# A change to a kernel

A Trainium2 kernel in Tile. Each change is traced through the code before it is run; then its result is given, and at the end why.

## The inputs

From the reference program:

~~~python
kernel_name = 'mk_xattn_ffn_d2_seqx_r4_0d2c97'
~~~

The reference program's inputs, by name, type and shape:

~~~text
x: float32 [4, 512, 256]
ctx_768: float32 [4, 1601, 192]
mask_BxS_bf1: bool [4, 512]
mask_BxS2_bf1: bool [4, 1601]
L0_xattn_Wq: float32 [256, 256]
L0_xattn_bq: float32 [256]
L0_xattn_Wk: float32 [192, 256]
L0_xattn_bk: float32 [256]
L0_xattn_Wv: float32 [192, 256]
L0_xattn_bv: float32 [256]
L0_xattn_Wo: float32 [256, 256]
L0_xattn_bo: float32 [256]
L0_ffn_Wg: float32 [256, 8]
L0_ffn_W11: float32 [8, 256, 512]
L0_ffn_W12: float32 [8, 256, 512]
L0_ffn_W2: float32 [8, 512, 256]
L1_xattn_Wq: float32 [256, 128]
L1_xattn_Wk: float32 [192, 128]
L1_xattn_Wv: float32 [192, 256]
L1_xattn_W_film_in: float32 [256, 512]
L1_xattn_b_film_in: float32 [512]
L1_xattn_W_film_out: float32 [256, 512]
L1_xattn_b_film_out: float32 [512]
L1_xattn_g_norm_in: float32 [256]
L1_xattn_b_norm_in: float32 [256]
L1_xattn_g_norm_out: float32 [256]
L1_xattn_b_norm_out: float32 [256]
L1_xattn_g_ffn: float32 [256]
L1_xattn_b_ffn: float32 [256]
L1_xattn_W1: float32 [256, 1024]
L1_xattn_b1: float32 [1024]
L1_xattn_W2: float32 [1024, 256]
L1_xattn_b2: float32 [256]
L1_xattn_log_dt: float32 [256]
L1_xattn_A_re: float32 [256, 64]
L1_xattn_A_im: float32 [256, 64]
L1_xattn_C_re: float32 [256, 64]
L1_xattn_C_im: float32 [256, 64]
L1_xattn_D_skip: float32 [256]
L1_xattn_mod_gate: float32 []
L1_ffn_Wq: float32 [16, 64, 256]
L1_ffn_Wk: float32 [16, 64, 256]
L1_ffn_Wv: float32 [8, 64, 256]
L1_ffn_Ws: float32 [16, 8, 256]
L1_ffn_Wd: float32 [16, 8, 256]
L1_ffn_Wo: float32 [8, 256, 64]
~~~

## The kernel

This version passes the check below. Parts that the changes do not touch are left out, as marked.

~~~python
import math
from contextlib import ExitStack
import numpy as np
import concourse.bass as bass
import concourse.tile as tile
from concourse import mybir
from concourse.masks import make_identity
from concourse._compat import with_exitstack
F32 = mybir.dt.float32
I32 = mybir.dt.int32
U8 = mybir.dt.uint8
AF = mybir.ActivationFunctionType
ALU = mybir.AluOpType
AX = mybir.AxisListType
PSUM = bass.MemoryType.PSUM
P = 128
B, S, C = 4, 512, 256
NT = B * S // P
QT = S // P
G, CKV = 1601, 192
NG = (G + P - 1) // P
GL = G - (NG - 1) * P
NKV = [(n * 512, min(512, G - n * 512)) for n in range((G + 511) // 512)]
EPS = 1e-5
AH, AD, AG = 16, 16, 4
CLAMP = 10000.0
FE, FI = 8, 512
XH, XD, TOPK = 4, 32, 32
XSCALE = 1.0 / math.sqrt(XD)
BIG = float(2.0**100)
TAKEN = -3.0e38
HID = 4 * C
NS = 64
SH, SD, SE = 16, 64, 8
TWO_PI = 2.0 * math.pi
PI_IN = 3.1415925
MAGIC = 12582912.0
# ... lines 38 to 40 left out
def load_attention(nc, a, wp, ident):
    w = {}
    w["wq"] = wp.tile([P, 2, 512], F32, name="wq")
    nc.sync.dma_start(w["wq"], a["a_wq"].rearrange("(k p) m -> p k m", p=P))
    w["bq"] = wp.tile([P, AG], F32, name="bq")
    nc.sync.dma_start(w["bq"], a["a_bq"])
    for n, width in (("wk", 512), ("wv", C)):
        w[n + "0"] = wp.tile([P, width], F32, name=n + "0", tag=n + "0")
        nc.sync.dma_start(w[n + "0"], a["a_" + n][0:P, :])
        w[n + "1"] = wp.tile([CKV - P + 1, width], F32, name=n + "1", tag=n + "1")
        nc.sync.dma_start(w[n + "1"], a["a_" + n][P:, :])
    w["wo"] = wp.tile([P, AG, C], F32, name="wo")
    nc.sync.dma_start(w["wo"], a["a_wo"].rearrange("(k p) m -> p k m", p=P))
    return w
def load_context(nc, a, pool, b):
    c0 = pool.tile([P, G], F32, name="c0", tag="c0")
    nc.sync.dma_start(c0, a["ctxT"][b, 0:P, :])
    c1 = pool.tile([CKV - P + 1, G], F32, name="c1", tag="c1")
    nc.sync.dma_start(c1[: CKV - P], a["ctxT"][b, P:CKV, :])
    nc.gpsimd.memset(c1[CKV - P :], 1.0)
    return c0, c1
def attend(nc, tc, a, xr, ident, ones, evac, normalized, flag):
    NU = 26
    LEAD = 34
    with ExitStack() as st:
        wp = st.enter_context(tc.tile_pool(name="a_w", bufs=1))
        p1 = st.enter_context(tc.tile_pool(name="a_1", bufs=1))
        p2 = st.enter_context(tc.tile_pool(name="a_2", bufs=2))
        p3 = st.enter_context(tc.tile_pool(name="a_3", bufs=3))
        ps_s = st.enter_context(tc.tile_pool(name="a_s", bufs=3, space=PSUM))
        ps_t = st.enter_context(tc.tile_pool(name="a_t", bufs=3, space=PSUM))
        ps_a = st.enter_context(tc.tile_pool(name="a_a", bufs=1, space=PSUM))
        ps_p = st.enter_context(tc.tile_pool(name="a_p", bufs=1, space=PSUM))
# ... lines 74 to 76 left out
        spread = wp.tile([4, P], F32, name="spread")
# ... lines 78 to 80 left out
        nms = [p1.tile([P, QT, P], F32, name=f"nm{i}", tag=f"nm{i}") for i in range(2)]
        for t in nms:
            nc.gpsimd.memset(t, 0.0)
        mx = p1.tile([P, B * AG, QT, 4, 4], F32, name="mx")
        sums = p1.tile([P, B * AG, 16], F32, name="sums")
        acc = ps_a.tile([P, S], F32, name="acc")
        nc.vector.memset(acc, 0.0)
        xnT, vs, kTs, qTs, qms, oNs, ous = {}, {}, {}, {}, {}, {}, {}
        def queries_in(b):
            xn = normalized([xr[b * QT + i] for i in range(QT)])
            xnT[b] = p2.tile([P, 2, S], F32, name="xnT", tag="xnT")
            for k in range(2):
                tp = ps_p.tile([P, QT, P], F32, name="tp", tag="pj")
                for i, s in enumerate(xn):
                    nc.tensor.transpose(tp[:, i, :], s[:, k * P : (k + 1) * P], ident)
                evac(xnT[b][:, k, :], tp.rearrange("p a b -> p (a b)"))
        def values(b, c):
            c0, c1 = ctx_sb[b]
            if c == 0:
                vs[b] = p2.tile([P, NG, AH, AD + 1], F32, name="v", tag="v")
                nc.gpsimd.memset(vs[b][:, :, :, AD : AD + 1], 1.0)
            v = vs[b]
            pv = ps_p.tile([P, 2, C], F32, name="pv", tag="pj")
            for i in range(min(2, NG - c)):
                wd = P if c + i < NG - 1 else GL
                cols = slice((c + i) * P, (c + i) * P + wd)
                nc.tensor.matmul(pv[:wd, i, :], c0[:, cols], w["wv0"], start=True, stop=False)
                nc.tensor.matmul(pv[:wd, i, :], c1[:, cols], w["wv1"], start=False, stop=True)
            if c + 1 < NG:
                evac(v[:, c : c + 2, :, 0:AD], pv.rearrange("p c (h d) -> p c h d", d=AD))
            else:
                evac(v[:GL, c, :, 0:AD], pv[:GL, 0, :].rearrange("p (h d) -> p h d", d=AD))
        def keys(gi, n):
            b, g = divmod(gi, AG)
            c0, c1 = ctx_sb[b]
            if n == 0:
                kTs[gi] = p3.tile([P, G], F32, name="kT", tag="kT")
            o, wd = NKV[n]
            cols = slice(g * P, (g + 1) * P)
            pk = ps_p.tile([P, 512], F32, name="pk", tag="pj")
            nc.tensor.matmul(pk[:, :wd], w["wk0"][:, cols], c0[:, o : o + wd], start=True, stop=False)
            nc.tensor.matmul(pk[:, :wd], w["wk1"][:, cols], c1[:, o : o + wd], start=False, stop=True)
            evac(kTs[gi][:, o : o + wd], pk[:, :wd])
        def queries(gi):
            b, g = divmod(gi, AG)
            pq = ps_p.tile([P, S], F32, name="pq", tag="pj")
            for k in range(2):
                nc.tensor.matmul(
                    pq, w["wq"][:, k, g * P : (g + 1) * P], xnT[b][:, k, :], start=(k == 0), stop=(k == 1)
                )
            qTs[gi] = p3.tile([P, S], F32, name="qT", tag="qT")
            nc.vector.tensor_scalar(qTs[gi], pq, w["bq"][:, g : g + 1], AD**-0.5, ALU.add, ALU.mult)
        def projections(gi):
            b, g = divmod(gi, AG)
            todo = []
            if g == 0:
                todo.append(lambda: queries_in(b))
            todo.append(lambda: queries(gi))
            todo += [lambda n=n: keys(gi, n) for n in range(len(NKV))]
            todo += [lambda c=c: values(b, c) for c in range(0, NG, 2) if g == min(1, c // 6)]
            return todo
        def maxima_mm(gi, u, pair):
            for j in (2 * pair, 2 * pair + 1):
                rows = slice(32 * j, 32 * j + AD)
                pss = ps_s.tile([P, 512], F32, name="pss", tag="pss")
                if u < 12:
                    qt, n = divmod(u, 3)
                    o, wd = NKV[n]
                    nc.tensor.matmul(
                        pss[:, :wd], qTs[gi][rows, qt * P : (qt + 1) * P], kTs[gi][rows, o : o + wd],
                        start=True, stop=True,
                    )
                    nc.vector.tensor_reduce(mx[:, gi, qt, j, n : n + 1], pss[:, :wd], AX.X, ALU.max)
                else:
                    o, wd = NKV[3]
                    for qt in range(QT):
                        nc.tensor.matmul(
                            pss[:, qt * wd : (qt + 1) * wd], qTs[gi][rows, qt * P : (qt + 1) * P],
                            kTs[gi][rows, o : o + wd], start=True, stop=True,
                        )
                    nc.vector.tensor_reduce(
                        mx[:, gi, :, j, 3], pss[:, : QT * wd].rearrange("p (q w) -> p q w", q=QT), AX.X, ALU.max
                    )
                yield
        def row_max(gi):
            nc.vector.tensor_reduce(
                nms[gi % 2].rearrange("p q (j r) -> p q j r", r=32)[:, :, :, AD], mx[:, gi], AX.X, ALU.max, negate=True
            )
        def shifted(gi):
            tp = ps_p.tile([P, QT, P], F32, name="tp", tag="pj")
            for qt in range(QT):
                nc.tensor.transpose(tp[:, qt, :], nms[gi % 2][:, qt, :], ident)
            qms[gi] = p2.tile([P, S], F32, name="qm", tag="qm")
            nc.vector.tensor_tensor(qms[gi], tp.rearrange("p a b -> p (a b)"), qTs[gi], ALU.add)
        def weights_mm(gi, c, pair, pT):
            wd = P if c < NG - 1 else GL
            for j in (2 * pair, 2 * pair + 1):
                rows = slice(32 * j, 32 * j + AD + 1)
                pst = ps_t.tile([P, S], F32, name="pst", tag="pst")
                nc.tensor.matmul(
                    pst[:wd, :], kTs[gi][rows, c * P : c * P + wd], qms[gi][rows, :], start=True, stop=True
                )
                nc.scalar.activation(pT[:wd, j, :], pst[:wd, :], AF.Exp)
                yield
        def gather(gi, c, pT):
            b, g = divmod(gi, AG)
            wd = P if c < NG - 1 else GL
            for j in range(4):
                nc.tensor.matmul(
                    acc[32 * j : 32 * j + AD + 1, :], vs[b][:wd, c, AG * g + j, :], pT[:wd, j, :],
                    start=(c == 0), stop=(c == NG - 1), tile_position=(0, 32 * j),
                )
        def taken(gi):
            ou = p2.tile([P, S], F32, name="ou", tag="ou")
            nc.scalar.copy(ou, acc)
            nc.sync.dma_start(sums[:, gi, :], ou.rearrange("(j r) q -> j r q", r=32)[:, AD, :])
            rs = p2.tile([P, 16], F32, name="rs", tag="rs")
            nc.vector.reciprocal(rs, sums[:, gi, :])
            r4 = p2.tile([4, S], F32, name="r4", tag="r4")
            nc.sync.dma_start(r4, rs)
            ous[gi] = (ou, r4)
        def scaled(gi):
            b, g = divmod(gi, AG)
            ou, r4 = ous.pop(gi)
            if g == 0:
                oNs[b] = p2.tile([P, AG, S], F32, name="oN", tag="oN")
            bc = ps_p.tile([P, S], F32, name="bc", tag="pj")
            nc.tensor.matmul(bc, spread, r4, start=True, stop=True)
            nc.vector.tensor_tensor(oNs[b][:, g, :], bc, ou, ALU.mult)
        def output(b, qt):
            po = ps_p.tile([P, C], F32, name="po", tag="pj")
            for g in range(AG):
                nc.tensor.matmul(
                    po, oNs[b][:, g, qt * P : (qt + 1) * P], w["wo"][:, g, :], start=(g == 0), stop=(g == AG - 1)
                )
            nc.vector.tensor_tensor(xr[b * QT + qt], po, xr[b * QT + qt], ALU.add)
        def s_unit(s):
            gi, i = divmod(s, NU)
            return maxima_mm(gi, i // 2, 1 - i % 2) if gi < B * AG else iter(())
        for f in projections(0) + projections(1):
            f()
        todo = []
        for s in range(0, LEAD, 2):
            x, y = s_unit(s), s_unit(s + 1)
            for _ in range(2):
                next(x), next(y)
            if s + 2 == NU:
                row_max(0)
            if s + 2 == NU + 4:
                shifted(0)
        late = {}
        def at(t, f):
            late.setdefault(t, []).append(f)
        pTs = {}
        n_slots = B * AG * NU
        for t in range(n_slots + 26):
            gi, i = divmod(t, NU)
            c, pair = divmod(i, 2)
            if i == 2 and gi + 2 < B * AG:
                if gi % AG == 0 and gi // AG + 1 < B:
                    ctx_sb[gi // AG + 1] = load_context(nc, a, p2, gi // AG + 1)
                todo += projections(gi + 2)
            if gi < B * AG:
                if pair == 0:
                    pTs[gi, c] = p3.tile([P, 4, S], F32, name="pT", tag="pT")
                x, y = weights_mm(gi, c, pair, pTs[gi, c]), s_unit(t + LEAD)
                for _ in range(2):
                    next(x), next(y, None)
            s = t + LEAD + 1
            if s % NU == 0 and s // NU <= B * AG:
                done = s // NU - 1
                row_max(done)
                at(t + 4, lambda done=done: shifted(done))
            if pair == 0 and t >= 4:
                g2, i2 = divmod(t - 4, NU)
                if g2 < B * AG:
                    gather(g2, i2 // 2, pTs.pop((g2, i2 // 2)))
                    if i2 // 2 == NG - 1:
                        taken(g2)
                        at(t + 11, lambda g2=g2: scaled(g2))
                        if g2 % AG == AG - 1:
                            for qt in range(QT):
                                at(t + 13 + 2 * qt, lambda b=g2 // AG, qt=qt: output(b, qt))
            for f in late.pop(t, ()):
                f()
            if todo and pair == 1:
                todo.pop(0)()
        assert not todo and not late
        m = p1.tile([P, B * AG * QT * 4], F32, name="m")
        nc.vector.tensor_reduce(m, mx.rearrange("p g q j n -> p (g q j) n"), AX.X, ALU.max)
        low = p1.tile([P, B * AG * QT * 4], F32, name="low")
        nc.vector.tensor_scalar(low, m, CLAMP, None, ALU.is_le)
        cnt = p1.tile([P, 2], F32, name="cnt")
        nc.vector.scalar_tensor_tensor(low, m, 104.0 - CLAMP, low, ALU.is_ge, ALU.mult, accum_out=cnt[:, 0:1])
        one = p1.tile([P, B * AG * 16], F32, name="one")
        nc.vector.tensor_scalar(one, sums.rearrange("p g c -> p (g c)"), 0.5, None, ALU.is_ge)
        nc.vector.tensor_reduce(cnt[:, 1:2], one, AX.X, ALU.add)
        pn = ps_p.tile([P, 2], F32, name="pn", tag="pj")
# ... lines 279 to 281 left out
def attend_any(nc, tc, a, xr, ident, ones, evac, normalized, to_channels):
    with ExitStack() as st:
        wp = st.enter_context(tc.tile_pool(name="g_w", bufs=1))
        p1 = st.enter_context(tc.tile_pool(name="g_1", bufs=1))
        p2 = st.enter_context(tc.tile_pool(name="g_2", bufs=2))
        ps_2 = st.enter_context(tc.tile_pool(name="g_p2", bufs=2, space=PSUM))
        ps_1 = st.enter_context(tc.tile_pool(name="g_p1", bufs=1, space=PSUM))
# ... lines 289 to 291 left out
        even = wp.tile([P, 2], F32, name="even")
        nc.gpsimd.memset(even, 1.0 / G)
        pick = wp.tile([P, 4, P], F32, name="pick")
        for j in range(4):
            nc.vector.tensor_copy(pick[:, j, :], ident[:, 32 * j + AD : 32 * j + AD + 1].to_broadcast([P, P]))
        spread = wp.tile([P, P], F32, name="spread")
# ... lines 298 to 301 left out
        oN = [p1.tile([P, AG, S], F32, name=f"oN{b}", tag=f"oN{b}") for b in range(B)]
        uni = p1.tile([P, B, AG], F32, name="uni")
        nans = p1.tile([P, B * AG, QT * 4 * len(NKV)], F32, name="nans")
        nm = p1.tile([P, QT, P], F32, name="nm")
        nc.gpsimd.memset(nm, 0.0)
        acc = ps_1.tile([P, S], F32, name="acc")
        nc.vector.memset(acc, 0.0)
        ua = ps_1.tile([P, 2], F32, name="ua")
        nc.vector.memset(ua, 0.0)
        for b in range(B):
            c0, c1 = load_context(nc, a, p1, b)
            xnT = p1.tile([P, 2, S], F32, name="xnT", tag="xnT")
            to_channels(xnT, normalized([xr[b * QT + i] for i in range(QT)]), ps_2, "pj")
            v = p1.tile([P, NG, AH, AD + 1], F32, name="v", tag="v")
            nc.gpsimd.memset(v[:, :, :, AD : AD + 1], 1.0)
            for c in range(NG):
                wd = P if c < NG - 1 else GL
                cols = slice(c * P, c * P + wd)
                pv = ps_2.tile([P, C], F32, name="pv", tag="pj")
# ... lines 321 to 323 left out
            for g in range(AG):
                gi = b * AG + g
                cols = slice(g * P, (g + 1) * P)
                kT = p2.tile([P, G], F32, name="kT", tag="kT")
                for o, wd in NKV:
                    pk = ps_2.tile([P, 512], F32, name="pk", tag="pj")
# ... lines 330 to 332 left out
                pq = ps_2.tile([P, S], F32, name="pq", tag="pj")
                for k in range(2):
                    nc.tensor.matmul(pq, w["wq"][:, k, cols], xnT[:, k, :], start=(k == 0), stop=(k == 1))
                qT = p2.tile([P, S], F32, name="qT", tag="qT")
                nc.vector.tensor_scalar(qT, pq, w["bq"][:, g : g + 1], AD**-0.5, ALU.add, ALU.mult)
                mx = p2.tile([P, QT, 4, 4], F32, name="mx", tag="mx")
                for qt in range(QT):
                    for j in range(4):
                        rows = slice(32 * j, 32 * j + AD)
                        for n, (o, wd) in enumerate(NKV):
                            pss = ps_2.tile([P, 512], F32, name="pss", tag="pss")
# ... lines 344 to 346 left out
                            sc = p2.tile([P, 512], F32, name="sc", tag="sc")
                            nc.vector.tensor_copy(sc[:, :wd], pss[:, :wd])
                            nc.vector.tensor_reduce(mx[:, qt, j, n : n + 1], sc[:, :wd], AX.X, ALU.max)
                            junk = p2.tile([P, 512], F32, name="junk", tag="junk")
# ... lines 351 to 355 left out
                neg = p2.tile([P, QT, 4], F32, name="neg", tag="neg")
# ... lines 357 to 360 left out
                tp = ps_2.tile([P, QT, P], F32, name="tp", tag="pj")
                for qt in range(QT):
                    nc.tensor.transpose(tp[:, qt, :], nm[:, qt, :], ident)
                nmT = p2.tile([P, S], F32, name="nmT", tag="nmT")
                nc.vector.tensor_copy(nmT, tp.rearrange("p a b -> p (a b)"))
                shift = p1.tile([P, 4, S], F32, name="shift", tag="shift")
                for j in range(4):
                    pb = ps_2.tile([P, S], F32, name="pb", tag="pj")
                    nc.tensor.matmul(pb, pick[:, j, :], nmT, start=True, stop=True)
                    nc.vector.tensor_copy(shift[:, j, :], pb)
                for c in range(NG):
                    wd = P if c < NG - 1 else GL
                    pT = p2.tile([P, 4, S], F32, name="pT", tag="pT")
                    for j in range(4):
                        rows = slice(32 * j, 32 * j + AD)
                        pst = ps_2.tile([P, S], F32, name="pst", tag="pss")
# ... lines 377 to 392 left out
                ou = p2.tile([P, S], F32, name="ou", tag="ou")
                nc.scalar.copy(ou, acc)
                pb = ps_2.tile([P, S], F32, name="pb", tag="pj")
# ... lines 396 to 398 left out
        nan1 = p1.tile([P, 1], F32, name="nan1")
        nc.vector.tensor_reduce(nan1, nans.rearrange("p g c -> p (g c)"), AX.X, ALU.add)
        pn = ps_2.tile([P, 1], F32, name="pn", tag="pj")
        nc.tensor.matmul(pn, ones, nan1, start=True, stop=True)
        anynan = p1.tile([P, 1], I32, name="anynan")
        nc.vector.tensor_scalar(anynan, pn, 0.5, None, ALU.is_gt)
        for b in range(B):
# ... lines 406 to 408 left out
            for qt in range(QT):
                po = ps_2.tile([P, C], F32, name="po", tag="pj")
# ... lines 411 to 416 left out
def kernel_body(ctx: ExitStack, tc: tile.TileContext, a: dict, out: bass.AP):
    nc = tc.nc
    const = ctx.enter_context(tc.tile_pool(name="const", bufs=1))
    small = ctx.enter_context(tc.tile_pool(name="small", bufs=3))
    lnp = ctx.enter_context(tc.tile_pool(name="lnp", bufs=5))
    ident = const.tile([P, P], F32, name="ident")
    make_identity(nc, ident)
    ones = const.tile([P, P], F32, name="ones")
    nc.gpsimd.memset(ones, 1.0)
    nhalf = const.tile([P, 4], F32, name="nhalf")
    nc.gpsimd.memset(nhalf, -0.5)
    rev_i = const.tile([P, 8], I32, name="rev_i")
    nc.gpsimd.iota(rev_i, pattern=[[-1, 8]], base=8, channel_multiplier=0)
    rev = const.tile([P, 8], F32, name="rev")
    nc.vector.tensor_copy(rev, rev_i)
    xr = []
    for t in range(NT):
        x_t = const.tile([P, C], F32, name=f"xr{t}", tag=f"xr{t}")
# ... lines 435 to 437 left out
    def evac(dst, src):
        flip[0] ^= 1
        if flip[0]:
            nc.scalar.copy(dst, src)
        else:
            nc.vector.tensor_copy(dst, src)
    def ln_stats(srcs):
        n = len(srcs)
        st = small.tile([P, 4, 6], F32, name="ln_st", tag="ln_st")
        mv = small.tile([P, 4, 2], F32, name="ln_mv", tag="ln_mv")
        for i, s in enumerate(srcs):
            nc.vector.bn_stats(st[:, i, :], s)
            nc.vector.bn_aggr(mv[:, i, :], st[:, i, :])
        ve = small.tile([P, 4], F32, name="ln_ve", tag="ln_ve")
        nc.vector.tensor_scalar(ve[:, :n], mv[:, :n, 1], EPS, None, ALU.add)
        rs = small.tile([P, 4], F32, name="ln_rs", tag="ln_rs")
        nc.gpsimd.tensor_tensor(rs[:, :n], ve[:, :n], nhalf[:, :n], ALU.pow)
        return mv, rs
    def normalize(dsts, srcs):
        mv, rs = ln_stats(srcs)
        for i, (d, s) in enumerate(zip(dsts, srcs)):
            nc.vector.tensor_scalar(d, s, mv[:, i, 0:1], rs[:, i : i + 1], ALU.subtract, ALU.mult)
    def normalized(srcs):
        got = [lnp.tile([P, C], F32, name="ln_x", tag="ln_x") for _ in srcs]
        normalize(got, srcs)
        return got
    def to_channels(dst, srcs, psum, tag):
        for k in range(2):
            tp = psum.tile([P, 4, P], F32, name="tp", tag=tag)
            for i, s in enumerate(srcs):
                nc.tensor.transpose(tp[:, i, :], s[:, k * P : (k + 1) * P], ident)
            evac(dst[:, k, :], tp.rearrange("p a b -> p (a b)"))
    def top2_mask(pool, src, n, tag):
        def wide(v):
            return v.unsqueeze(2).to_broadcast([P, n, 8])
        rev_w = rev.unsqueeze(1).to_broadcast([P, n, 8])
        mask = pool.tile([P, n, 8], F32, name=f"{tag}_mask", tag=f"{tag}_mask")
        cur = src
        for k in range(2):
            top = pool.tile([P, n], F32, name=f"{tag}_top", tag=f"{tag}_top")
            nc.vector.tensor_reduce(top, cur, AX.X, ALU.max)
            t = pool.tile([P, n, 8], F32, name=f"{tag}_t", tag=f"{tag}_t")
            nc.vector.tensor_tensor(t, cur, wide(top), ALU.is_equal)
            nc.vector.tensor_tensor(t, t, rev_w, ALU.mult)
            first = pool.tile([P, n], F32, name=f"{tag}_first", tag=f"{tag}_first")
            nc.vector.tensor_reduce(first, t, AX.X, ALU.max)
            if k == 0:
                nc.vector.tensor_tensor(mask, t, wide(first), ALU.is_equal)
                rest = pool.tile([P, n, 8], F32, name=f"{tag}_rest", tag=f"{tag}_rest")
# ... lines 487 to 492 left out
    flag = const.tile([1, 1], I32, name="flag")
# ... lines 494 to 498 left out
    keep = mid.enter_context(tc.tile_pool(name="keep", bufs=1))
    kT4 = keep.tile([P, 4, C], F32, name="kT4")
    with ExitStack() as st:
        p1 = st.enter_context(tc.tile_pool(name="f_1", bufs=1))
        p2 = st.enter_context(tc.tile_pool(name="f_2", bufs=2))
        p3 = st.enter_context(tc.tile_pool(name="f_3", bufs=3))
        ps_h = st.enter_context(tc.tile_pool(name="f_h", bufs=2, space=PSUM))
        ps_1 = st.enter_context(tc.tile_pool(name="f_ps", bufs=1, space=PSUM))
        def load_expert(e):
            w11 = p2.tile([P, 2, FI], F32, name="w11", tag="w11")
            nc.sync.dma_start(w11, a["f_w11"][e].rearrange("(k p) i -> p k i", p=P))
            w12 = p2.tile([P, 2, FI], F32, name="w12", tag="w12")
            nc.sync.dma_start(w12, a["f_w12"][e].rearrange("(k p) i -> p k i", p=P))
            w2 = p2.tile([P, 4, C], F32, name="w2", tag="w2")
            nc.sync.dma_start(w2, a["f_w2"][e].rearrange("(k p) o -> p k o", p=P))
            return w11, w12, w2
        wg = p1.tile([P, 2, FE], F32, name="wg")
        nc.sync.dma_start(wg, a["f_wg"].rearrange("(k p) e -> p k e", p=P))
        xnT = [p1.tile([P, 2, S], F32, name=f"fx{b}", tag=f"fx{b}") for b in range(B)]
        pg = ps_1.tile([P, NT, FE], F32, name="pg", tag="pg")
# ... lines 519 to 526 left out
        sm = p1.tile([P, NT, FE], F32, name="sm")
        gm = p1.tile([P, NT], F32, name="gm")
        def wide(v):
            return v.unsqueeze(2).to_broadcast([P, NT, FE])
# ... lines 531 to 543 left out
        def s4_tile(name):
            return p1.tile([P, C], F32, name=name, tag=name)
        def twice(name, src):
            t = s4_tile(name)
            nc.gpsimd.dma_start(t[0:NS], src)
            nc.gpsimd.dma_start(t[NS:P], src)
            return t
# ... lines 551 to 608 left out
        u = p1.tile([P, C, 4], F32, name="u")
# ... lines 610 to 627 left out
        quarter = p1.tile([P, 1], F32, name="quarter")
        nc.gpsimd.memset(quarter[0:NS], 0.25)
        nc.gpsimd.memset(quarter[NS:P], 0.0)
        angle0 = p1.tile([P, 1], F32, name="angle0")
        ts(angle0, quarter, TWO_PI, None, ALU.mult)
        fmax = p1.tile([P, 1], F32, name="fmax")
        ts(fmax, quarter, 0.4999997, None, ALU.add)
        fmin = p1.tile([P, 1], F32, name="fmin")
        ts(fmin, quarter, -0.4999997, None, ALU.add)
        step_i = p1.tile([P, P], I32, name="step_i")
        nc.gpsimd.iota(step_i, pattern=[[1, P]], base=0, channel_multiplier=0)
        step = p1.tile([P, P], F32, name="step")
        nc.vector.tensor_copy(step, step_i)
        DB = C // FE
        def s4_block(i):
            ch = slice(i * DB, (i + 1) * DB)
            step_w = step.unsqueeze(1).to_broadcast([P, DB, P])
            v = p1.tile([P, DB, P], F32, name="s_v", tag="s_v")
            nc.gpsimd.tensor_tensor(v, ph[:, ch].unsqueeze(2).to_broadcast([P, DB, P]), step_w, ALU.mult)
            w = p2.tile([P, DB, P], F32, name="s_w", tag="s_w")
# ... lines 648 to 652 left out
            m = p1.tile([P, DB, P], F32, name="s_m", tag="s_m")
# ... lines 654 to 656 left out
            pk = ps_1.tile([P, DB, 4], F32, name="pk", tag="pk")
# ... lines 658 to 661 left out
        for e in range(FE):
# ... lines 663 to 665 left out
            for b in range(B):
                hT = p2.tile([P, 4, S], F32, name="hT", tag="hT")
                for i in range(4):
                    cols = slice(i * P, (i + 1) * P)
                    pa = ps_h.tile([P, S], F32, name="pa", tag="pa")
                    pb = ps_h.tile([P, S], F32, name="pb", tag="pb")
# ... lines 672 to 675 left out
                    sg = p3.tile([P, S], F32, name="sg", tag="sg")
                    nc.scalar.activation(sg, pa, AF.Silu)
                    nc.vector.tensor_tensor(hT[:, i, :], pb, sg, ALU.mult)
                for qt in range(QT):
                    t = b * QT + qt
                    po = ps_h.tile([P, 4, P], F32, name="po", tag="po")
# ... lines 682 to 686 left out
    keep2 = mid.enter_context(tc.tile_pool(name="keep2", bufs=1))
    xl = [keep2.tile([P, QT, C], F32, name=f"xl{b}", tag=f"xl{b}") for b in range(B)]
    ctT = [keep2.tile([P, 2, S], F32, name=f"ctT{b}", tag=f"ctT{b}") for b in range(B)]
    with ExitStack() as st:
        wp = st.enter_context(tc.tile_pool(name="x_w", bufs=1))
        p1 = st.enter_context(tc.tile_pool(name="x_1", bufs=1))
        p2 = st.enter_context(tc.tile_pool(name="x_2", bufs=2))
        ps_sc = st.enter_context(tc.tile_pool(name="x_sc", bufs=3, space=PSUM))
        ps_2 = st.enter_context(tc.tile_pool(name="x_ps2", bufs=2, space=PSUM))
        ps_1 = st.enter_context(tc.tile_pool(name="x_ps1", bufs=1, space=PSUM))
        def load_ctx2(b):
            c0 = p1.tile([P, G], F32, name="c0", tag="c0")
            nc.sync.dma_start(c0, a["ctxT"][b, 0:P, :])
            c1 = p1.tile([CKV - P, G], F32, name="c1", tag="c1")
            nc.sync.dma_start(c1, a["ctxT"][b, P:CKV, :])
            return c0, c1
        wq = wp.tile([P, 2, 2, P], F32, name="xwq")
        nc.sync.dma_start(wq, a["x_wq"].rearrange("(k p) (c m) -> p k c m", p=P, c=2))
        wk0 = wp.tile([P, 2, P], F32, name="xwk0")
        nc.sync.dma_start(wk0, a["x_wk"][0:P, :].rearrange("p (c m) -> p c m", c=2))
        wk1 = wp.tile([CKV - P, 2, P], F32, name="xwk1")
        nc.sync.dma_start(wk1, a["x_wk"][P:, :].rearrange("p (c m) -> p c m", c=2))
        wv0 = wp.tile([P, C], F32, name="xwv0")
        nc.sync.dma_start(wv0, a["x_wv"][0:P, :])
        wv1 = wp.tile([CKV - P, C], F32, name="xwv1")
        nc.sync.dma_start(wv1, a["x_wv"][P:, :])
        tmask = wp.tile([P, NT], U8, name="tmask")
        nc.sync.dma_start(tmask, a["tmask"])
        tm4 = wp.tile([P, NT], F32, name="tm4")
        nc.vector.tensor_scalar(tm4, tmask, 1.0 / XH, None, ALU.mult)
        nxt = load_ctx2(0)
        for b in range(B):
# ... lines 719 to 722 left out
            xlT = p2.tile([P, 2, S], F32, name="xlT", tag="xlT")
            to_channels(xlT, [xl[b][:, i, :] for i in range(QT)], ps_2, "am")
            mrow = p1.tile([P, G], U8, name="mrow", tag="mrow")
            qT = p2.tile([P, 2, S], F32, name="xqT", tag="xqT")
            kT = p1.tile([P, 2, G], F32, name="xkT", tag="xkT")
            for c in range(2):
                pq = ps_2.tile([P, 512], F32, name="pq", tag="mm")
# ... lines 730 to 732 left out
                for o, w in NKV:
                    pk = ps_2.tile([P, 512], F32, name="pk", tag="mm")
# ... lines 735 to 742 left out
            v = p1.tile([P, NG, C], F32, name="xv", tag="xv")
            for c in range(0, NG, 2):
                pv = ps_2.tile([P, 2, C], F32, name="pv", tag="mm")
# ... lines 746 to 754 left out
            for qt in range(QT):
                t = b * QT + qt
                es, dgs = [], []
                for h in range(XH):
                    rows = slice(64 * (h % 2), 64 * (h % 2) + XD + 1)
                    sc = p2.tile([P, G], F32, name="sc", tag="sc")
                    for o, w in NKV:
                        pss = ps_sc.tile([P, 512], F32, name="pss", tag="pss")
# ... lines 763 to 767 left out
                    top = small.tile([P, TOPK], F32, name="top", tag="top")
                    left = p2.tile([P, G], F32, name="left", tag="left")
# ... lines 770 to 775 left out
                    nb = small.tile([P, 1], F32, name="nb", tag="nb")
                    nc.vector.tensor_scalar(nb, top[:, 0:1], -XSCALE, None, ALU.mult)
                    et = small.tile([P, TOPK], F32, name="et", tag="et")
                    ssum = small.tile([P, 1], F32, name="ssum", tag="ssum")
                    nc.scalar.activation(et, top, AF.Exp, bias=nb, scale=XSCALE, accum_out=ssum)
                    rs = small.tile([P, 1], F32, name="xrs", tag="xrs")
                    nc.vector.reciprocal(rs, ssum)
                    dg = p1.tile([P, P], F32, name="dg", tag="dg", bufs=6)
                    nc.vector.tensor_scalar(dg, ident, rs, tm4[:, t : t + 1], ALU.mult, ALU.mult)
                    ex = p1.tile([P, G], F32, name="ex", tag="ex", bufs=5)
# ... lines 786 to 790 left out
                amT = p2.tile([P, NG, P], F32, name="amT", tag="amT")
                for c in range(0, NG, 4):
                    pm = ps_2.tile([P, 4, P], F32, name="pm", tag="am")
# ... lines 794 to 804 left out
                pc = ps_1.tile([P, 2, P], F32, name="pc", tag="pc")
# ... lines 806 to 812 left out
    with ExitStack() as st:
        wp = st.enter_context(tc.tile_pool(name="y_w", bufs=1))
        p1 = st.enter_context(tc.tile_pool(name="y_1", bufs=1))
        p2 = st.enter_context(tc.tile_pool(name="y_2", bufs=2))
        ps_a = st.enter_context(tc.tile_pool(name="y_a", bufs=6, space=PSUM))
        ps_t = st.enter_context(tc.tile_pool(name="y_t", bufs=2, space=PSUM))
        fwd = wp.tile([P, 4, 1024], F32, name="fwd")
        nc.sync.dma_start(fwd, a["dft"].rearrange("(k p) f -> p k f", p=P))
        wfi = wp.tile([P, 2, 2 * C], F32, name="wfi")
        nc.sync.dma_start(wfi, a["x_wfi"].rearrange("(k p) m -> p k m", p=P))
        wfo = wp.tile([P, 2, 2 * C], F32, name="wfo")
        nc.sync.dma_start(wfo, a["x_wfo"].rearrange("(k p) m -> p k m", p=P))
        bfi = wp.tile([1, 2 * C], F32, name="bfi")
        nc.sync.dma_start(bfi, a["x_bfi"])
        bfo = wp.tile([1, 2 * C], F32, name="bfo")
        nc.sync.dma_start(bfo, a["x_bfo"])
        b2 = wp.tile([1, C], F32, name="b2")
        nc.sync.dma_start(b2, a["x_b2"])
        gate = wp.tile([P, 1], F32, name="gate")
        nc.sync.dma_start(gate, a["x_gate"].to_broadcast([P, 1]))
        row = {}
        for name in ("gi", "bi", "go", "bo", "dskip"):
            row[name] = wp.tile([P, C], F32, name=f"row_{name}", tag=f"row_{name}")
            nc.sync.dma_start(row[name], a[f"x_{name}"].to_broadcast([P, C]))
        inv = wp.tile([P, 8, S], F32, name="inv")
        nc.sync.dma_start(inv, a["idft"].rearrange("(k p) t -> p k t", p=P))
        gf = wp.tile([P, 2], F32, name="gf")
        nc.sync.dma_start(gf, a["x_gf"])
        bf = wp.tile([P, 2], F32, name="bf")
        nc.sync.dma_start(bf, a["x_bf"])
        b1 = wp.tile([P, HID // P], F32, name="b1")
        nc.sync.dma_start(b1, a["x_b1"])
        w1 = wp.tile([P, 2, HID], F32, name="w1")
        nc.sync.dma_start(w1, a["x_w1"].rearrange("(k p) m -> p k m", p=P))
        w2 = wp.tile([P, HID // P, C], F32, name="xw2")
        nc.sync.dma_start(w2, a["x_w2"].rearrange("(k p) m -> p k m", p=P))
        kad = wp.tile([P, 4, 2, C], F32, name="kad")
        kbb = wp.tile([P, 4, C], F32, name="kbb")
        for f in range(4):
            px = ps_a.tile([P, 2, C], F32, name="px", tag="pa")
# ... lines 853 to 862 left out
        def over(r):
            return r.unsqueeze(1).to_broadcast([P, QT, C])
        for b in range(B):
            film = []
            for n, (w, bias) in enumerate(((wfi, bfi), (wfo, bfo))):
                fs = p1.tile([P, QT, C], F32, name=f"fs{n}", tag=f"fs{n}")
                fh = p1.tile([P, QT, C], F32, name=f"fh{n}", tag=f"fh{n}")
                for qt in range(QT):
                    pf = ps_a.tile([P, 2 * C], F32, name="pf", tag="pa")
# ... lines 872 to 877 left out
            xin = p2.tile([P, QT, C], F32, name="xin", tag="xin")
            normalize([xin[:, i, :] for i in range(QT)], [xl[b][:, i, :] for i in range(QT)])
            nc.vector.tensor_tensor(xin, xin, over(row["gi"]), ALU.mult)
# ... lines 881 to 883 left out
            yf = p1.tile([P, 8, C], F32, name="yf", tag="yf")
            for f in range(4):
                px = ps_a.tile([P, 2, C], F32, name="px", tag="pa")
# ... lines 887 to 892 left out
                m1 = p2.tile([P, 2, C], F32, name="m1", tag="m1")
                nc.vector.tensor_tensor(m1, px, kad[:, f, :, :], ALU.mult)
                m2 = p2.tile([P, 2, C], F32, name="m2", tag="m2")
# ... lines 896 to 898 left out
            xt = p1.tile([P, QT, C], F32, name="xt", tag="xt")
            nc.gpsimd.tensor_tensor(xin, xin, over(row["dskip"]), ALU.mult)
            for qt in range(QT):
                py = ps_a.tile([P, C], F32, name="py", tag="pa")
# ... lines 903 to 909 left out
            hT = p1.tile([P, 2, S], F32, name="yhT", tag="yhT")
            for k in range(2):
                tp = ps_t.tile([P, 4, P], F32, name="tp", tag="tp")
# ... lines 913 to 917 left out
            h1 = p1.tile([P, HID // P, S], F32, name="h1", tag="h1")
            for m in range(HID // P):
                ph1 = ps_a.tile([P, S], F32, name="ph1", tag="pa")
# ... lines 921 to 923 left out
            for qt in range(QT):
                po = ps_a.tile([P, C], F32, name="po", tag="pa")
# ... lines 926 to 929 left out
            yo = p1.tile([P, QT, C], F32, name="yo", tag="yo")
# ... lines 931 to 936 left out
    with ExitStack() as st:
        wp = st.enter_context(tc.tile_pool(name="d_w", bufs=1))
        p1 = st.enter_context(tc.tile_pool(name="d_1", bufs=1))
        p2 = st.enter_context(tc.tile_pool(name="d_2", bufs=2))
        p3 = st.enter_context(tc.tile_pool(name="d_3", bufs=4))
        ps_m = st.enter_context(tc.tile_pool(name="d_m", bufs=2, space=PSUM))
        ps_s = st.enter_context(tc.tile_pool(name="d_s", bufs=2, space=PSUM))
        ps_t = st.enter_context(tc.tile_pool(name="d_t", bufs=2, space=PSUM))
        ps_v = st.enter_context(tc.tile_pool(name="d_v", bufs=2, space=PSUM))
        def load_w(name, key, k, m):
            t = wp.tile([P, k, m], F32, name=name, tag=name)
            nc.sync.dma_start(t, a[key].rearrange("(k p) m -> p k m", p=P))
            return t
# ... lines 950 to 954 left out
        NH = SH * SD // P
        for b in range(B):
            xnT = p2.tile([P, 2, S], F32, name="dxT", tag="dxT")
            to_channels(xnT, normalized([xr[b * QT + i] for i in range(QT)]), ps_t, "tp")
            gv = p1.tile([P, QT * SH, SE], F32, name="gv", tag="gv")
            go = p1.tile([P, QT * SH, SE], F32, name="go", tag="go")
            pj = p1.tile([P, QT, SE, SD], F32, name="pj", tag="pj")
            for qt in range(QT):
                cols = slice(qt * P, (qt + 1) * P)
                pg = ps_m.tile([P, 2, SH, SE], F32, name="pg", tag="mm")
# ... lines 965 to 970 left out
                pp = ps_m.tile([P, SE * SD], F32, name="pp", tag="mm")
# ... lines 972 to 978 left out
            qT = p1.tile([P, NH, S], F32, name="dqT", tag="dqT")
            kT = p1.tile([P, NH, S], F32, name="dkT", tag="dkT")
            for m in range(NH):
                cols = slice(m * P, (m + 1) * P)
                pq = ps_m.tile([P, S], F32, name="pq", tag="mm")
# ... lines 984 to 986 left out
                pk = ps_m.tile([P, S], F32, name="pk", tag="mm")
# ... lines 988 to 990 left out
            v = p1.tile([P, QT, SH, SD], F32, name="dv", tag="dv")
            for qt in range(QT):
                for e in range(SE):
# ... lines 994 to 997 left out
                    else:
                        tmp = p3.tile([P, SH, SD], F32, name="tmp", tag="tmp")
                        nc.vector.tensor_tensor(tmp, m_w, p_w, ALU.mult)
                        nc.gpsimd.tensor_tensor(v[:, qt, :, :], v[:, qt, :, :], tmp, ALU.add)
            for it in range(QT):
                t = b * QT + it
                ao = p2.tile([P, SH, SD], F32, name="ao", tag="ao")
                for half in range(2):
                    pav = ps_v.tile([P, 8, SD], F32, name="pav", tag="pav")
                    sums = small.tile([P, 8], F32, name="sums", tag="sums")
                    for j in range(8):
                        h = half * 8 + j
                        rows = slice(64 * (h % 2), 64 * (h % 2) + SD)
                        pss = ps_s.tile([P, S], F32, name="pss", tag="pss")
# ... lines 1012 to 1014 left out
                        nm = small.tile([P, 1], F32, name="dnm", tag="dnm")
                        nc.vector.tensor_reduce(nm, pss, AX.X, ALU.max, negate=True)
                        pe = p3.tile([P, S], F32, name="pe", tag="pe")
                        nc.scalar.activation(pe, pss, AF.Exp, bias=nm, accum_out=sums[:, j : j + 1])
                        tp = ps_t.tile([P, 4, P], F32, name="tp", tag="tp")
                        for c in range(4):
                            nc.tensor.transpose(tp[:, c, :], pe[:, c * P : (c + 1) * P], ident)
                        pT = p3.tile([P, 4, P], F32, name="dpT", tag="dpT")
# ... lines 1023 to 1025 left out
                    rs = small.tile([P, 8], F32, name="drs", tag="drs")
# ... lines 1027 to 1030 left out
                agg = p2.tile([P, SE, SD], F32, name="agg", tag="agg")
                for h in range(SH):
# ... lines 1033 to 1036 left out
                    else:
                        tmp2 = p3.tile([P, SE, SD], F32, name="tmp2", tag="tmp2")
                        nc.vector.tensor_tensor(tmp2, m_w, a_w, ALU.mult)
                        nc.gpsimd.tensor_tensor(agg, agg, tmp2, ALU.add)
                tp = ps_t.tile([P, 4, P], F32, name="tp", tag="tp")
                for c in range(4):
                    nc.tensor.transpose(tp[:, c, :], agg[:, 2 * c : 2 * c + 2, :].rearrange("p e d -> p (e d)"), ident)
                aT = p2.tile([P, 4, P], F32, name="aT", tag="aT")
                evac(aT, tp)
                po = ps_m.tile([P, C], F32, name="po", tag="mm")
                for c in range(4):
                    nc.tensor.matmul(po, aT[:, c, :], wo[:, c, :], start=(c == 0), stop=(c == 3))
                ot = p2.tile([P, C], F32, name="ot", tag="ot")
                nc.vector.tensor_tensor(ot, po, xr[t], ALU.add)
                nc.sync.dma_start(out[t * P : (t + 1) * P, :], ot)
def _padded(w, heads, width, each):
    got = np.zeros((w.shape[0], heads, each), w.dtype)
    got[:, :, :width] = w.reshape(w.shape[0], heads, width)
    return got.reshape(w.shape[0], heads * each)
def _dft():
    t, f = np.arange(512), np.arange(512)
    w = 2.0 * np.pi * ((t[:, None] * f[None, :]) % 1024) / 1024
    re, im = np.cos(w), -np.sin(w)
    im[:, 0] = 1.0 - 2.0 * (t % 2)
    weight = np.where(f == 0, 1.0, 2.0) / 1024
    fwd = np.concatenate([re, im], 1)
    inv = np.concatenate([re * weight, im * weight], 1).T
    return fwd.astype(np.float32), np.ascontiguousarray(inv).astype(np.float32)
# ... lines 1065 to 1117 left out
def kernel(**inputs):
# ... lines 1119 to 1122 left out
    aps = {
        k[3:]: nc.dram_tensor(k, v.shape, mybir.dt.from_np(v.dtype), kind="ExternalInput").ap()
        for k, v in arrays.items()
    }
    out = nc.dram_tensor("out_0_dram", (B * S, C), F32, kind="ExternalOutput").ap()
# ... lines 1128 to 1132 left out
~~~

## The check

Each version is built for the chip and then run in the instruction-level simulator with its race detector on. The run must end, and the outputs must be finite and agree with the reference within bounds. A version can fail by a data race, a semaphore race, a deadlock, NaN or inf, wrong values, a read of memory that it has not written, or a refusal by the build. The simulator fills memory that was never written with NaN and refuses most reads of bytes that still belong to an earlier tile. Tile gives a tile its slot at its first write; tiles of one tag take their slots in the order in which the code first writes them, while other ready work may be reordered; a deadlock over slots is found when the kernel is built.

## Change 1, to the kernel above

~~~diff
--- before.py
+++ after.py
@@ -61,7 +61,7 @@
     return c0, c1
 def attend(nc, tc, a, xr, ident, ones, evac, normalized, flag):
     NU = 26
-    LEAD = 34
+    LEAD = 30
     with ExitStack() as st:
         wp = st.enter_context(tc.tile_pool(name="a_w", bufs=1))
         p1 = st.enter_context(tc.tile_pool(name="a_1", bufs=1))
@@ -94,6 +94,7 @@
                 for i, s in enumerate(xn):
                     nc.tensor.transpose(tp[:, i, :], s[:, k * P : (k + 1) * P], ident)
                 evac(xnT[b][:, k, :], tp.rearrange("p a b -> p (a b)"))
+                yield
         def values(b, c):
             c0, c1 = ctx_sb[b]
             if c == 0:
@@ -106,10 +107,13 @@
                 cols = slice((c + i) * P, (c + i) * P + wd)
                 nc.tensor.matmul(pv[:wd, i, :], c0[:, cols], w["wv0"], start=True, stop=False)
                 nc.tensor.matmul(pv[:wd, i, :], c1[:, cols], w["wv1"], start=False, stop=True)
+                if i == 0 and c + 1 < NG:
+                    yield
             if c + 1 < NG:
                 evac(v[:, c : c + 2, :, 0:AD], pv.rearrange("p c (h d) -> p c h d", d=AD))
             else:
                 evac(v[:GL, c, :, 0:AD], pv[:GL, 0, :].rearrange("p (h d) -> p h d", d=AD))
+            yield
         def keys(gi, n):
             b, g = divmod(gi, AG)
             c0, c1 = ctx_sb[b]
@@ -119,8 +123,11 @@
             cols = slice(g * P, (g + 1) * P)
             pk = ps_p.tile([P, 512], F32, name="pk", tag="pj")
             nc.tensor.matmul(pk[:, :wd], w["wk0"][:, cols], c0[:, o : o + wd], start=True, stop=False)
+            if wd == 512:
+                yield
             nc.tensor.matmul(pk[:, :wd], w["wk1"][:, cols], c1[:, o : o + wd], start=False, stop=True)
             evac(kTs[gi][:, o : o + wd], pk[:, :wd])
+            yield
         def queries(gi):
             b, g = divmod(gi, AG)
             pq = ps_p.tile([P, S], F32, name="pq", tag="pj")
@@ -128,16 +135,19 @@
                 nc.tensor.matmul(
                     pq, w["wq"][:, k, g * P : (g + 1) * P], xnT[b][:, k, :], start=(k == 0), stop=(k == 1)
                 )
+                if k == 0:
+                    yield
             qTs[gi] = p3.tile([P, S], F32, name="qT", tag="qT")
             nc.vector.tensor_scalar(qTs[gi], pq, w["bq"][:, g : g + 1], AD**-0.5, ALU.add, ALU.mult)
+            yield
         def projections(gi):
             b, g = divmod(gi, AG)
             todo = []
             if g == 0:
-                todo.append(lambda: queries_in(b))
-            todo.append(lambda: queries(gi))
-            todo += [lambda n=n: keys(gi, n) for n in range(len(NKV))]
-            todo += [lambda c=c: values(b, c) for c in range(0, NG, 2) if g == min(1, c // 6)]
+                todo.append(queries_in(b))
+            todo.append(queries(gi))
+            todo += [keys(gi, n) for n in range(len(NKV))]
+            todo += [values(b, c) for c in range(0, NG, 2) if g == min(1, c // 6)]
             return todo
         def maxima_mm(gi, u, pair):
             for j in (2 * pair, 2 * pair + 1):
@@ -172,6 +182,7 @@
                 nc.tensor.transpose(tp[:, qt, :], nms[gi % 2][:, qt, :], ident)
             qms[gi] = p2.tile([P, S], F32, name="qm", tag="qm")
             nc.vector.tensor_tensor(qms[gi], tp.rearrange("p a b -> p (a b)"), qTs[gi], ALU.add)
+            yield
         def weights_mm(gi, c, pair, pT):
             wd = P if c < NG - 1 else GL
             for j in (2 * pair, 2 * pair + 1):
@@ -207,36 +218,50 @@
             bc = ps_p.tile([P, S], F32, name="bc", tag="pj")
             nc.tensor.matmul(bc, spread, r4, start=True, stop=True)
             nc.vector.tensor_tensor(oNs[b][:, g, :], bc, ou, ALU.mult)
+            yield
         def output(b, qt):
             po = ps_p.tile([P, C], F32, name="po", tag="pj")
             for g in range(AG):
                 nc.tensor.matmul(
                     po, oNs[b][:, g, qt * P : (qt + 1) * P], w["wo"][:, g, :], start=(g == 0), stop=(g == AG - 1)
                 )
+                if g == 1:
+                    yield
             nc.vector.tensor_tensor(xr[b * QT + qt], po, xr[b * QT + qt], ALU.add)
+            yield
         def s_unit(s):
             gi, i = divmod(s, NU)
             return maxima_mm(gi, i // 2, 1 - i % 2) if gi < B * AG else iter(())
         for f in projections(0) + projections(1):
-            f()
-        todo = []
+            for _ in f:
+                pass
         for s in range(0, LEAD, 2):
             x, y = s_unit(s), s_unit(s + 1)
             for _ in range(2):
                 next(x), next(y)
             if s + 2 == NU:
                 row_max(0)
-            if s + 2 == NU + 4:
-                shifted(0)
+            if s + 2 == NU + 2:
+                list(shifted(0))
+        due, todo, now = [], [], []
+        def step():
+            while True:
+                if not now:
+                    if not due and not todo:
+                        return
+                    now.append((due or todo).pop(0))
+                if next(now[0], now) is None:
+                    return
+                now.clear()
         late = {}
         def at(t, f):
             late.setdefault(t, []).append(f)
         pTs = {}
-        n_slots = B * AG * NU
-        for t in range(n_slots + 26):
+        n_steps = B * AG * NU
+        for t in range(n_steps + 40):
             gi, i = divmod(t, NU)
             c, pair = divmod(i, 2)
-            if i == 2 and gi + 2 < B * AG:
+            if i == 1 and gi + 2 < B * AG:
                 if gi % AG == 0 and gi // AG + 1 < B:
                     ctx_sb[gi // AG + 1] = load_context(nc, a, p2, gi // AG + 1)
                 todo += projections(gi + 2)
@@ -250,22 +275,25 @@
             if s % NU == 0 and s // NU <= B * AG:
                 done = s // NU - 1
                 row_max(done)
-                at(t + 4, lambda done=done: shifted(done))
+                at(t + 2, shifted(done))
+            due[:0] = late.pop(t, ())
             if pair == 0 and t >= 4:
                 g2, i2 = divmod(t - 4, NU)
                 if g2 < B * AG:
                     gather(g2, i2 // 2, pTs.pop((g2, i2 // 2)))
                     if i2 // 2 == NG - 1:
                         taken(g2)
-                        at(t + 11, lambda g2=g2: scaled(g2))
+                        at(t + 11, scaled(g2))
                         if g2 % AG == AG - 1:
                             for qt in range(QT):
-                                at(t + 13 + 2 * qt, lambda b=g2 // AG, qt=qt: output(b, qt))
-            for f in late.pop(t, ()):
-                f()
-            if todo and pair == 1:
-                todo.pop(0)()
-        assert not todo and not late
+                                at(t + 13 + 2 * qt, output(g2 // AG, qt))
+            if pair == 1:
+                step()
+                if 1.8 * (len(todo) + len(due)) > (NU - i) / 2:
+                    step()
+            if gi >= B * AG:
+                step()
+        assert not todo and not late and not due and not now
         m = p1.tile([P, B * AG * QT * 4], F32, name="m")
         nc.vector.tensor_reduce(m, mx.rearrange("p g q j n -> p (g q j) n"), AX.X, ALU.max)
         low = p1.tile([P, B * AG * QT * 4], F32, name="low")
~~~

### Trace

1. Hunks in the diff's order.
 - `LEAD = 34` becomes 30: the offset of the maxima units ahead of the weights units (tags `pss`, `pst`).
 - `queries_in`, `values`, `keys`, `queries`: become generators with a `yield` inside and at the end. They hold a tile of tag `pj` (pool `a_p`, one buffer, one bank) across a `yield`.
 - `projections`: returns generators in place of lambdas.
 - `shifted`, `scaled`, `output`: generators, also on `pj`.
 - Prologue: drains the generators; `shifted(0)` moves to `s + 2 == NU + 2`.
 - `due`, `todo`, `now`, `step()`: new queueing. The loop runs 456 trips, projections are queued at `i == 1`, `shifted` is due at `t + 2`, and the closing assertion is wider.

2. `step()` mechanics. `next(now[0], now)` gives None at a `yield`, so `step` returns with the generator still in `now`. When the generator ends, the sentinel list comes back, `now.clear()` runs, and the loop pops the next generator. Can two generators have `pj` open together? `now` holds one, and a pop happens only under `if not now:`. The prologue's `list(shifted(0))` comes after `for _ in f: pass` has ended each projection, and `pn` comes after `not now` is asserted. The one `pj` slot is therefore always read out by its evacuation before another first write is emitted, and no slot cycle arises.

3. Accumulation across a yield. `keys` yields between `start=True, stop=False` and `start=False, stop=True`. What runs on TensorE between? Matmuls into `pss`, `pst` and `acc`, tiles of other pools. The Trainium skill's PSUM page says a first matmul of a group clears written-bits over its own 2 KiB bank and the quadrants it writes. The open `pj` bank keeps its bits. In `values` the second half's start clears the bits of the first half in the same bank, but that first group has already stopped and keeps its data. `output` and `queries` follow the same pattern in a bank of their own.

4. Lead by hand. The prologue runs s = 0, 2, ..., 28, which is units 0..29. Trip t emits `s_unit(t + 30)`, so t = 0 takes unit 30 with no gap. `row_max(0)` falls at s = 24, after units 24 and 25; `shifted(0)` at s = 26, which is below 30 and so reached. In the loop `s = t + 31`; at t = 21, s = 52 and unit 51, the last of group 1, was emitted in that same trip. The last is t = 385 for group 15. All maxima of a group precede its `row_max`.

5. Is `shifted(gi)` emitted before `weights_mm(gi, ...)` reads `qms[gi]`? It enters the front of `due` at offset i = 23 of the previous window; weights begin at the next i = 0. Steps at 23 and 25 are guaranteed. The longest generator has two yields, so an open one is at its first or second. At its first, step 23 brings it to the second and step 25 ends it and emits `shifted`; at its second, step 23 emits `shifted`. No late item arrives at 24 or 25: `scaled` arrives at 13, outputs at 15, 17, 19, 21. Closed on any load.

6. Are the keys and queries of gi+2 emitted in time? Unit 26(gi+2) falls at offset 22 of window gi; it needs `qTs` and key block 0. Block 1 is needed at 24, block 2 at 26, block 3 (u = 12) at 46. Step counts: queries_in 2, queries 2, keys 2, 2, 2, 1 (the last width is 65), values 2 each except c = 12 with 1.
 - Window gi%4 == 2 (nine items). i=1: queries_in, remaining 8, 14.4 > 12.5, second step. i=3: queries, 12.6 > 11.5, both. i=5: keys 0, 10.8 > 10.5, both. i=7: keys 1 half, 9 > 9.5 fails. i=9: finished, 9 > 8.5, keys 2 half. i=11: finished. i=13: `scaled`, then keys 3. Values follow at 15 to 21; 23: `shifted` and half of values 4; 25: its end. Everything is on time.
 - Window gi%4 == 3. Queries at 1, keys 0 at 3, keys 1 at 5, keys 2 at 7 and 9, keys 3 at 9. At 13 values 6 finishes and `scaled` follows, since 1.8*4 = 7.2 > 6.5. The last values go at 23, and nothing carries over.

7. Window gi%4 == 0, the tightest, with outputs (gi = 4, 8, 12). Queries at 1, 3; keys 0 at 5, 7; keys 1 at 9, 11; 13 pops `scaled`. i=15: output 0 half, 3.6 > 5.5 fails. i=17: output 0 ends, 5.4 > 4.5, output 1 half. 19: output 1 ends, output 2 half. 21: output 2 ends, output 3 half. 23: output 3 ends, then `shifted`. 25: keys 2 half, one item remains, 1.8 > 0.5, keys 2 ends with its `evac`. Block 2 is first read at offset 26, one trip later. Keys 3 carries over and is emitted at i = 1 of the next window, against its reader at i = 20. In time, with one trip of margin.

8. Window gi%4 == 1 with that carry: keys 3 at 1, queries 3 and 5, keys 0 at 7 and 9, keys 1 at 11 and 13, `scaled` at 15, keys 2 at 17 and 19, keys 3 at 21, `shifted` at 23. No deadline is missed. Window 0 has no outputs and no carry: keys 0 ends at 7, keys 3 at 17.

9. `due[:0] = ...` puts later arrivals in front. Can `output` overtake `scaled`, which writes `oNs[b][:, 3, :]`? Only if `scaled` still waits at 15. In window gi%4 == 0 the open generator at 11 is at its last yield, so 13 pops `scaled`. Order among outputs is free: each touches its own `xr` tile. In window gi%4 == 1 `scaled` waits until 15, but no output is queued there. Closed.

10. Slots of the multi-buffered tags. `kT` and `qT` have 3: a key tile for gi+2 is first written at i >= 1 of window gi, and the last weights of gi-1 were emitted at i = 25 before. `qm` has 2: `qms[gi+1]` takes the slot of gi-1, whose weights have ended. `ln_x` has 5 and `queries_in` holds 4, with no other user while it is suspended. `ctx_sb` for batch 2 loads at gi = 4, when `keys(3, ...)` was emitted in window 1. `vs[b]` is complete by window 4b-1 and first gathered at 4b, trip 4. `ou`, `r4` (2): `scaled` goes by offset 15, before the next `taken` at 2.

11. Lazy bodies: `b`, `c`, `gi`, `n` are bound when the generator is made; `ctx_sb[b]` is read at its first `next`, after the load line in the same trip or earlier.

12. The end. `taken(15)` falls at t = 418, `scaled` is due at 429 and outputs at 431, 433, 435, 437. For gi >= 16 each trip has an extra `step`, so odd trips give two: output 3 ends its two halves at 437, and 438 clears `now`. The loop runs to 455, so `late`, `due`, `todo` and `now` are all empty at the assertion.

13. No new operand, tile shape or engine appears, so legality and space are unaffected. The printed lines use `n_steps` consistently. Lines 279 to 281, after `pn`, are left out and do not decide the schedule above.

14. Weighing. No fault was met. The riskiest access is `maxima_mm` reading key block 2 at offset 26 in windows with outputs. It is closed by the second `step()` under `1.8 * (len(todo) + len(due)) > (NU - i) / 2` at i = 25, which emits that block's `evac` one trip before. The expectation is that the version builds, ends and agrees with the reference.

Verdict before the run: it passes the check (chance of passing: 91 in 100).

### Result

The version passed the check. It also gave the right result on a Trainium2 chip.

## Why change 1 passed

A near version read memory that it had not written, or went out of bounds:

~~~text
RuntimeError: Attempt to read data for sbuf tensor kT_2395 (id: 152) accessed memory that's potentially conflicting with
  - kT_1025 (line 121, id: 82)
~~~

From that version to this one:

~~~diff
--- before.py
+++ after.py
@@ -62,5 +62,5 @@
 def attend(nc, tc, a, xr, ident, ones, evac, normalized, flag):
     NU = 26
-    LEAD = 34
+    LEAD = 30
     with ExitStack() as st:
         wp = st.enter_context(tc.tile_pool(name="a_w", bufs=1))
@@ -242,5 +242,5 @@
             if s + 2 == NU:
                 row_max(0)
-            if s + 2 == NU + 4:
+            if s + 2 == NU + 2:
                 list(shifted(0))
         due, todo, now = [], [], []
~~~

The tightest point is window `gi % 4 == 0` with outputs (gi = 4, 8, 12). `queries`, key blocks 0 and 1, `scaled` and four `output` generators go ahead, then `shifted`. Block 2 therefore gets both halves and its `evac` only at i = 25, the second half through `if 1.8 * (len(todo) + len(due)) > (NU - i) / 2:` (1.8 > 0.5).

`s_unit(t + LEAD)` with `LEAD = 30` first reads block 2 at offset 52 + 4 - 30 = 26, one trip later.

The near version has `LEAD = 34`: the same read falls at offset 22. Recounting that window with `shifted` due at 19 still puts block 2 at 25. At 22 the columns of the new `kT` hold bytes of the tile of three groups earlier (`p3`, three slots), which the message reports as `kT_2395` against `kT_1025`. That these are groups 6 and 3 is likely; the message names no group.

In the kernel before the change 34 was safe: `todo.pop(0)()` emitted a whole key block per odd trip and the `late` work ran beside it, so block 2 was out at i = 9 of that window.

The deciding rule comes from the code and the message: Tile orders a read only after writes already emitted.

The trace in hindsight. Steps 6 and 7 decided it: the readers at offsets 22, 24, 26 and 46, and block 2 of the output window emitted at 25. Recounting all four window types, the prologue (`row_max` at s = 24, `shifted` at s = 26) and the tail (418, 429, 437) gives the same numbers. No step that the verdict rests on is false; step 1 is loose only for `queries_in`, whose `tp` is already evacuated at each `yield`, so no `pj` tile is open across it. The pass settles that the one-trip margin of step 7 is enough; the near run shows that four trips less is not. No step rested on left-out lines.

To carry over. When work emitted whole is cut into generators that share one step budget, recount for each kind of window the trip in which every block is written against the trip of its first reader, taking the window with most queued late work first.
